# Graph attention kernel: the limit that decides at run time between the factored path and the general row-softmax path

A Trainium2 kernel in raw Bass, reviewed for correctness before it was run.

## The reference

~~~python
import numpy as np
import jax
import jax.numpy as jnp
def _softmax(x, axis=-1):
    return jax.nn.softmax(x, axis=axis)
def _gelu(x):
    return jax.nn.gelu(x, approximate=True)
def _silu(x):
    return jax.nn.silu(x)
def _sigmoid(x):
    return jax.nn.sigmoid(x)
def _layernorm(x, axis=-1, eps=1e-05):
    m = jnp.mean(x, axis=axis, keepdims=True)
    v = jnp.var(x, axis=axis, keepdims=True)
    return (x - m) / jnp.sqrt(v + eps)
def _scatter_add(tgt, idx, src, axis=0):
    return tgt.at[idx].add(src)
def _segment_sum(src, seg, n):
    return jax.ops.segment_sum(src, seg, n)
kernel_name = 'mk_adj_preln_d1_adj_r2_e39c36'
def setup_inputs(seed: int=0):
    np.random.seed(seed)
    _w = jnp.asarray
    def _rec_inputs():
        import jax
        import jax.numpy as jnp
        _gk = jax.random.key(seed)
        x = -0.0005207 + 1.001 * jax.random.normal(jax.random.fold_in(_gk, 1), (4096, 128), jnp.float32)
        _w = (1.0 + jnp.arange(4096, dtype=jnp.float32)) ** (-0.5)
        _w = _w / _w.mean()
        _pij = jnp.clip(0.00390625 * _w[:, None] * _w[None, :], 0.0, 1.0)
        _a = jax.random.uniform(jax.random.fold_in(_gk, 2), (4096, 4096)) < _pij
        adj = _a.astype(jnp.int32)
        return (x, adj)
    x, adj = _rec_inputs()
    def _L0_gnn_setup():
        import jax, jax.numpy as jnp
        import numpy as np
        ALPHA = 0.2
        NEG_INF = -9000000000000000.0
        key = jax.random.key(seed)
        k1, k2, k3, k4 = jax.random.split(key, 4)
        N, F_in, F_out = (4096, 128, 128)
        x = jax.random.normal(k1, (N, F_in), dtype=jnp.float32)
        adj = jax.random.randint(k2, (N, N), 0, 2, dtype=jnp.int32)
        W = jax.random.normal(k3, (F_in, F_out), dtype=jnp.float32) * (1.0 / np.sqrt(F_in))
        a = jax.random.normal(k4, (2 * F_out, 1), dtype=jnp.float32) * 0.05
        return {'x': x, 'adj': adj, 'W': W, 'a': a}
    _L0_gnn_all = _L0_gnn_setup()
    _L0_gnn_in = {k: v for k, v in _L0_gnn_all.items() if k in ('W', 'a')}
    del _L0_gnn_all
    return {'x': x, 'adj': adj, 'L0_gnn_W': _L0_gnn_in['W'], 'L0_gnn_a': _L0_gnn_in['a']}
def reference(x, adj, L0_gnn_W, L0_gnn_a):
    import jax
    import jax.numpy as jnp
    def _L0_gnn_ref(x, adj, W, a):
        import jax, jax.numpy as jnp
        import numpy as np
        ALPHA = 0.2
        NEG_INF = -9000000000000000.0
        h = x @ W
        F_out = h.shape[1]
        a1 = a[:F_out, 0]
        a2 = a[F_out:, 0]
        s1 = h @ a1
        s2 = h @ a2
        e = jax.nn.leaky_relu(s1[:, None] + s2[None, :], negative_slope=ALPHA)
        scores = jnp.where(adj > 0, e, NEG_INF)
        attention = jax.nn.softmax(scores, axis=1)
        h_prime = attention @ h
        return jax.nn.elu(h_prime)
    h = jnp.maximum(_layernorm(x, axis=-1), 0.0)
    x = x + _L0_gnn_ref(h, adj, L0_gnn_W, L0_gnn_a)
    return x
_drawn_inputs = setup_inputs
def setup_inputs(seed=0):
    import zlib
    import numpy as np
    out = dict(_drawn_inputs(seed))
    spreads = {}
    factors = {}
    for name, (base, spread) in spreads.items():
        noise = np.random.default_rng([zlib.crc32(name.encode()), seed]).standard_normal(out[name].shape)
        drawn = base * np.exp(spread * noise) if base else spread * noise
        out[name] = jnp.asarray(drawn.astype(out[name].dtype))
    for name, factor in factors.items():
        out[name] = (out[name] * factor).astype(out[name].dtype)
    return out
~~~

## The kernel before

This version passed the check below.

~~~python
import concourse.bass as bass
from concourse import mybir
from contextlib import ExitStack
def gat_kernel(nc: bass.Bass, x: bass.AP, adj: bass.AP, adjT: bass.AP, W: bass.AP, wT: bass.AP, a: bass.AP,
               out: bass.AP):
    import math
    fp32 = mybir.dt.float32
    fp16 = mybir.dt.float16
    bf16 = mybir.dt.bfloat16
    i32 = mybir.dt.int32
    ALU = mybir.AluOpType
    ACT = mybir.ActivationFunctionType
    AX = mybir.AxisListType
    P = 128
    N, F = x.shape
    T = N // P
    GT = 4
    G = T // GT
    GC = GT * P
    ST = 8
    S = T // ST
    SC = ST * P
    U = T // GT
    UC = GT * SC
    R = 4
    D = F + 1
    EPS = 1e-5
    SLOPE = 0.2
    NEG = -9000000000000000.0
    LIFT = 2.0 ** 96
    LOGTOP = 12 * math.log(2.0)
    GSCALE = 1024.0
    WINDOW = 6.0
    NORM2_MAX, NORM2_MIN = 30.0, 2.0 ** -8
    TRUNC = 1.0 - 2.0 ** -11
    x_v = x.rearrange("(p t) f -> p t f", p=P)
    out_v = out.rearrange("(p t) f -> p t f", p=P)
    adj_v = adj.rearrange("(p t) n -> t p n", p=P)
    ctx = ExitStack()
    with ctx:
        def sb(name, shape, dt=fp32):
            return ctx.enter_context(nc.sbuf_tensor(name, shape, dt))
        def sem(name):
            return ctx.enter_context(nc.semaphore(name))
        xs = sb("xs", [P, T, F])
        ww = sb("ww", [P, F + 2])
        wT_sb = sb("wT_sb", [P, F])
        a_sb = sb("a_sb", [P, 2])
        wa_bc = sb("wa_bc", [P, P])
        ident = sb("ident", [P, P])
        ones = sb("ones", [P, P])
        bst = sb("bst", [P, T, 6])
        mv = sb("mv", [P, T, 2])
        std = sb("std", [P, T])
        rstd = sb("rstd", [P, T])
        ysum = sb("ysum", [P, G + 1])
        ysum_bc = sb("ysum_bc", [P, P])
        hsum = sb("hsum", [P, F])
        hs = sb("hs", [P, T, D])
        sc = sb("sc", [P, T, 2])
        st = sb("st", [P, 4])
        m5 = sb("m5", [P, 1])
        diag = sb("diag", [4, 4])
        mx = sb("mx", [P, 4])
        bias_cq = sb("bias_cq", [P, 1])
        neg_m2 = sb("neg_m2", [P, 1])
        viol = sb("viol", [P, 4])
        flag = sb("flag", [P, 1], i32)
        sq = sb("sq", [P, F])
        cp = sb("cp", [P, N])
        qf = sb("qf", [P, T])
        qp = sb("qp", [P, T])
        vf = sb("vf", [P, T])
        gf = sb("gf", [P, 2, GT, D])
        gs = sb("gs", [P, T, 2 * D], fp16)
        ring = sb("ring", [P, R, UC], i32)
        mask = sb("mask", [P, 2, UC], bf16)
        w = sb("w", [P, 2, GT, SC])
        xn = w[:, 0, 0, :].rearrange("p (g k f) -> p g k f", g=2, k=GT)
        yT = w[:, 0, 1, :].rearrange("p (g n) -> p g n", g=2)
        zt = sb("zt", [P, ST])
        rt = sb("rt", [P, ST])
        late = sb("late", [P, ST * (2 * D + 2 * F)])
        s1_bc = late[:, 0:N]
        acc = late[:, 0:ST * 2 * D].rearrange("p (k c) -> p k c", k=ST)
        res = late[:, ST * 2 * D:ST * (2 * D + F)].rearrange("p (k c) -> p k c", k=ST)
        en = late[:, ST * (2 * D + F):ST * (2 * D + 2 * F)].rearrange("p (k c) -> p k c", k=ST)
        row_adj = ring[:, 0, :]
        scores = w[:, 0, :, :].rearrange("p b n -> p (b n)")
        penalty = w[:, 1, :, :].rearrange("p b n -> p (b n)")
        scores_t = scores.rearrange("p (q t) -> p t q", t=T)
        s2_bc = cp[:, :]
        s2_bc_t = cp[:, :].rearrange("p (q t) -> p t q", t=T)
        probs_T = late[:, 0:GC]
        g_hp = late[:, GC:GC + F]
        g_en = late[:, GC + F:GC + 2 * F]
        g_res = late[:, GC + 2 * F:GC + 3 * F]
        g_cols = late[:, GC + 3 * F:GC + 3 * F + 4]
        neg_max, den = g_cols[:, 0:1], g_cols[:, 1:2]
        ps = ctx.enter_context(nc.psum_tensor("ps", [P, 8, 512], fp32))
        cp16 = cp[:, :].bitcast(fp16).rearrange("p (n h) -> p n h", h=2)
        qp16 = qp[:, :].bitcast(fp16).rearrange("p (n h) -> p n h", h=2)
        w16 = [[w[:, k, b, :].bitcast(fp16).rearrange("p (n h) -> p n h", h=2) for b in range(GT)] for k in range(2)]
        x_in = [sem(f"x_in{c}") for c in range(4)]
        w_in = sem("w_in")
        adj_in = [sem(f"adj_in{k}") for k in range(R)]
        out_done = sem("out_done")
        ident_zero = sem("ident_zero")
        ident_ready = sem("ident_ready")
        wa_mm = sem("wa_mm")
        ww_ready = sem("ww_ready")
        norm_ready = sem("norm_ready")
        dve_step = sem("dve_step")
        act_step = sem("act_step")
        pool_step = sem("pool_step")
        var_ready = sem("var_ready")
        std_ready = sem("std_ready")
        xn_ready = sem("xn_ready")
        xT_ready = sem("xT_ready")
        yT_ready = sem("yT_ready")
        h_mm = sem("h_mm")
        s1_mm = sem("s1_mm")
        h_ready = sem("h_ready")
        s1_ready = sem("s1_ready")
        ysum_ready = sem("ysum_ready")
        hsum_mm = sem("hsum_mm")
        hsum_ready = sem("hsum_ready")
        st_ready = sem("st_ready")
        st_t = sem("st_t")
        diag_ready = sem("diag_ready")
        mx_mm = sem("mx_mm")
        bias_ready = sem("bias_ready")
        flag_ready = sem("flag_ready")
        v_ready = sem("v_ready")
        qc_hi = sem("qc_hi")
        qc_ready = sem("qc_ready")
        gf_ready = sem("gf_ready")
        g_hi = sem("g_hi")
        g_ready = sem("g_ready")
        mask_ready = sem("mask_ready")
        w_ready = sem("w_ready")
        w_used = sem("w_used")
        acc_done = sem("acc_done")
        evac_a = sem("evac_a")
        evac_d = sem("evac_d")
        t_ready = sem("t_ready")
        r_ready = sem("r_ready")
        hp_ready = sem("hp_ready")
        hz_ready = sem("hz_ready")
        en_ready = sem("en_ready")
        res_ready = sem("res_ready")
        gen_col = sem("gen_col")
        gen_row = sem("gen_row")
        gen_s2 = sem("gen_s2")
        gen_adj = sem("gen_adj")
        gen_step = sem("gen_step")
        gen_scores = sem("gen_scores")
        gen_probs = sem("gen_probs")
        gen_turned = sem("gen_turned")
        gen_copied = sem("gen_copied")
        gen_num = sem("gen_num")
        gen_min = sem("gen_min")
        gen_exp = sem("gen_exp")
        gen_res = sem("gen_res")
        gen_out = sem("gen_out")
        block = ctx.enter_context(nc.Block())
        def chosen(eng):
            eng.wait_ge(flag_ready, 1)
            return eng.value_load(flag[0:1, 0:1], min_val=0, max_val=1)
        @block.sync
        def _(sp):
            for c in range(4):
                sp.dma_start(xs[:, c * 8:(c + 1) * 8, :], x_v[:, c * 8:(c + 1) * 8, :]).then_inc(x_in[c], 16)
            for k in range(R):
                sp.dma_start(ring[:, k, :], adjT[k // U, k % U]).then_inc(adj_in[k], 16)
            adj_units = adjT.rearrange("s u p n -> (s u) p n")
            general = chosen(sp)
            with sp.If(general == 0):
                with sp.Fori(1, S * U // R) as r:
                    for k in range(R):
                        sp.wait_ge(mask_ready, r * R + (k - R + 1))
                        sp.dma_start(ring[:, k, :], adj_units[r * R + k]).then_inc(adj_in[k], 16)
            with sp.If(general == 1):
                for k in range(R):
                    sp.wait_ge(adj_in[k], 16)
                sp.dma_start(row_adj, adj_v[0]).then_inc(gen_adj, 16)
                with sp.Fori(1, T) as t:
                    sp.wait_ge(gen_scores, t)
                    sp.dma_start(row_adj, adj_v[t]).then_inc(gen_adj, 16)
        @block.gpsimd
        def _(pool):
            nc.gpsimd.memset(ones[:, :], 1.0)
            nc.gpsimd.memset(hs[:, :, F:D], 1.0)
            nc.gpsimd.memset(ident[:, :], 0.0).then_inc(ident_zero, 1)
            pool.wait_ge(ident_zero, 1)
            nc.gpsimd.affine_select(out=ident[:, :], in_=ident[:, :], compare_op=ALU.not_equal, fill=1.0,
                                    base=0, pattern=[[-1, P]], channel_multiplier=1).then_inc(ident_ready, 1)
            general = chosen(pool)
            with pool.If(general == 0):
                pool.wait_ge(v_ready, 1)
                for u in range(U):
                    if u >= 2:
                        pool.wait_ge(g_ready, u - 1)
                    for k in range(GT):
                        t = u * GT + k
                        last = nc.gpsimd.tensor_scalar(gf[:, u % 2, k, :], hs[:, t, :], vf[:, t:t + 1], GSCALE,
                                                       ALU.mult, ALU.mult)
                    last.then_inc(gf_ready, 1)
                    pool.wait_ge(g_hi, u + 1)
                    nc.gpsimd.tensor_tensor(gs[:, u * GT:(u + 1) * GT, D:2 * D], gf[:, u % 2, :, :],
                                            gs[:, u * GT:(u + 1) * GT, 0:D], ALU.subtract).then_inc(g_ready, 1)
                with pool.Fori(0, S) as s:
                    pool.wait_ge(res_ready, s + 1)
                    pool.dma_start(out_v[:, bass.ds(s * ST, ST), :], res[:, :, :]).then_inc(out_done, 16)
                pool.wait_ge(out_done, 16 * S)
            with pool.If(general == 1):
                with pool.Fori(0, T) as t:
                    pool.wait_ge(gen_res, t + 1)
                    pool.dma_start(out_v[:, bass.ds(t, 1), :], g_res.unsqueeze(1)).then_inc(gen_out, 16)
                pool.wait_ge(gen_out, 16 * T)
        @block.tensor
        def _(pe):
            pe.wait_ge(w_in, 48)
            nc.tensor.matmul(ps[:, 7, 0:2], wT_sb[:, :], a_sb[:, :], start=True, stop=True).then_inc(wa_mm, 1)
            pe.wait_ge(ident_ready, 1)
            def transposes(g):
                pe.wait_ge(xn_ready, g + 1)
                if g >= 2:
                    pe.wait_ge(yT_ready, g - 1)
                for k in range(GT):
                    last = nc.tensor.transpose(ps[:, g % 2, k * P:(k + 1) * P], xn[:, g % 2, k, :], ident[:, :])
                last.then_inc(xT_ready, 1)
            transposes(0)
            pe.wait_ge(ww_ready, 1)
            for g in range(G):
                if g + 1 < G:
                    transposes(g + 1)
                pe.wait_ge(yT_ready, g + 1)
                if g >= 2:
                    pe.wait_ge(s1_ready, g - 1)
                nc.tensor.matmul(ps[:, 6 + g % 2, :], wa_bc[:, :], yT[:, g % 2, :], start=True,
                                 stop=True).then_inc(s1_mm, 1)
                if g >= 2:
                    pe.wait_ge(h_ready, g - 1)
                for k in range(GT):
                    last = nc.tensor.matmul(ps[:, 2 + 2 * (g % 2) + k // 2, (k % 2) * 256:(k % 2) * 256 + F + 2],
                                            yT[:, g % 2, k * P:(k + 1) * P], ww[:, :], start=True, stop=True)
                last.then_inc(h_mm, 1)
            pe.wait_ge(st_ready, 1)
            pe.wait_ge(norm_ready, 1)
            nc.tensor.transpose(ps[0:4, 0, 0:P], st[:, :], ident[:, :]).then_inc(st_t, 1)
            pe.wait_ge(diag_ready, 1)
            nc.tensor.matmul(ps[:, 1, 0:4], ones[0:4, :], diag[:, :], start=True, stop=True).then_inc(mx_mm, 1)
            pe.wait_ge(ysum_ready, 1)
            pe.wait_ge(s1_ready, G)
            nc.tensor.matmul(ps[:, 7, 0:F], ysum_bc[:, :], ww[:, 0:F], start=True, stop=True).then_inc(hsum_mm, 1)
            pe.wait_ge(hsum_ready, 1)
            pe.wait_ge(h_ready, G)
            pe.wait_ge(bias_ready, 1)
            def super_tile(s, first):
                for u in range(U):
                    if first:
                        pe.wait_ge(g_ready, u + 1)
                    for b in range(GT):
                        pe.wait_ge(w_ready, (s * U + u) * GT + b + 1)
                        jb = u * GT + b
                        for i in range(ST):
                            if jb == 0 and not first:
                                if i % 2 == 0:
                                    pe.wait_ge(evac_a, (s - 1) * 4 + i // 2 + 1)
                                else:
                                    pe.wait_ge(evac_d, (s - 1) * 4 + i // 2 + 1)
                            hi = w16[u % 2][b][:, i * P:(i + 1) * P, 1]
                            lo = w16[u % 2][b][:, i * P:(i + 1) * P, 0]
                            nc.tensor.matmul(ps[:, i, 0:2 * D], hi, gs[:, jb, :], start=(jb == 0), stop=False)
                            last = nc.tensor.matmul(ps[:, i, 0:D], lo, gs[:, jb, 0:D], start=False,
                                                    stop=(jb == T - 1))
                            if jb == T - 1:
                                last.then_inc(acc_done, 1)
                    if u < U - 1:
                        last.then_inc(w_used, 1)
            general = chosen(pe)
            with pe.If(general == 0):
                super_tile(0, True)
                with pe.Fori(1, S) as s:
                    super_tile(s, False)
            with pe.If(general == 1):
                with pe.Fori(0, T) as t:
                    pe.wait_ge(gen_col, t + 1)
                    nc.tensor.matmul(ps[:, 0, 0:P], sq[:, :], ident[:, :], start=True, stop=True).then_inc(gen_row, 1)
                with pe.Fori(0, T) as t:
                    pe.wait_ge(gen_probs, t + 1)
                    for g in range(G):
                        for k in range(GT):
                            last = nc.tensor.transpose(ps[:, 0, k * P:(k + 1) * P], scores_t[:, g * GT + k, :],
                                                       ident[:, :])
                        last.then_inc(gen_turned, 1)
                        pe.wait_ge(gen_copied, t * G + (g + 1))
                        for k in range(GT):
                            j = g * GT + k
                            last = nc.tensor.matmul(ps[:, 1, 0:F], probs_T[:, k * P:(k + 1) * P], hs[:, j, 0:F],
                                                    start=(j == 0), stop=(j == T - 1))
                    last.then_inc(gen_num, 1)
        @block.scalar
        def _(act):
            act.dma_start(wT_sb[:, :], wT).then_inc(w_in, 16)
            act.dma_start(ww[:, 0:F], W).then_inc(w_in, 16)
            act.dma_start(a_sb[:, :], a).then_inc(w_in, 16)
            act.wait_ge(w_in, 48)
            nc.scalar.activation(sq[:, :], wT_sb[:, :], ACT.Square, accum_out=st[:, 3:4]).then_inc(norm_ready, 1)
            def deviations(c):
                act.wait_ge(var_ready, c + 1)
                nc.scalar.activation(std[:, c * 8:(c + 1) * 8], mv[:, c * 8:(c + 1) * 8, 1], ACT.Sqrt,
                                     bias=EPS).then_inc(std_ready, 1)
            deviations(0)
            for c in range(4):
                if c < 3:
                    deviations(c + 1)
                for g in (2 * c, 2 * c + 1):
                    act.wait_ge(xT_ready, g + 1)
                    if g >= 2:
                        act.wait_ge(h_mm, g - 1)
                    nc.scalar.activation(yT[:, g % 2, :], ps[:, g % 2, :], ACT.Relu,
                                         accum_out=ysum[:, g:g + 1]).then_inc(yT_ready, 1)
                    act.wait_ge(s1_mm, g + 1)
                    nc.scalar.copy(s1_bc[:, g * GC:(g + 1) * GC], ps[:, 6 + g % 2, :]).then_inc(s1_ready, 1)
            act.wait_ge(bias_ready, 1)
            act.wait_ge(s1_ready, G)
            nc.scalar.activation(vf[:, :], sc[:, :, 1], ACT.Exp, bias=neg_m2[:, :]).then_inc(v_ready, 1)
            nc.scalar.activation(qf[:, :], sc[:, :, 1], ACT.Exp, bias=bias_cq[:, :],
                                 scale=SLOPE - 1.0).then_inc(act_step, 1)
            act.wait_ge(act_step, 1)
            nc.scalar.mul(qp16[:, :, 1], qf[:, :], TRUNC).then_inc(qc_hi, 1)
            for s in range(S):
                nc.scalar.activation(s1_bc[:, s * SC:(s + 1) * SC], s1_bc[:, s * SC:(s + 1) * SC], ACT.Exp,
                                     bias=bias_cq[:, :], scale=1.0 - SLOPE).then_inc(act_step, 1)
                act.wait_ge(act_step, s + 2)
                nc.scalar.mul(cp16[:, s * SC:(s + 1) * SC, 1], s1_bc[:, s * SC:(s + 1) * SC],
                              TRUNC).then_inc(qc_hi, 1)
            def g_high(u):
                act.wait_ge(gf_ready, u + 1)
                nc.scalar.copy(gs[:, u * GT:(u + 1) * GT, 0:D], gf[:, u % 2, :, :]).then_inc(g_hi, 1)
            def finish(s):
                for i in range(0, ST, 2):
                    act.wait_ge(acc_done, s * ST + i + 1)
                    nc.scalar.copy(acc[:, i, :], ps[:, i, 0:2 * D]).then_inc(evac_a, 1)
                act.wait_ge(r_ready, s + 1)
                for i in range(ST):
                    last = nc.scalar.mul(en[:, i, :], acc[:, i, 0:F], rt[:, i:i + 1])
                last.then_inc(hp_ready, 1)
                act.wait_ge(hz_ready, s + 1)
                nc.scalar.activation(en[:, :, :], en[:, :, :], ACT.Exp).then_inc(en_ready, 1)
            def units(s, first):
                for u in range(U):
                    if first:
                        g_high(u)
                    act.wait_ge(adj_in[u % R], 16 * (s * (U // R) + u // R + 1))
                    if not (first and u < 2):
                        act.wait_ge(w_ready, (s * U + u - 1) * GT)
                    nc.scalar.activation(mask[:, u % 2, :], ring[:, u % R, :], ACT.Relu,
                                         scale=LIFT).then_inc(mask_ready, 1)
                    if u == 1 and not first:
                        finish(s - 1)
            general = chosen(act)
            with act.If(general == 0):
                units(0, True)
                with act.Fori(1, S) as s:
                    units(s, False)
                finish(S - 1)
            with act.If(general == 1):
                with act.Fori(0, T) as t:
                    act.wait_ge(gen_scores, t + 1)
                    nc.scalar.activation(scores, scores, ACT.Exp, bias=neg_max, accum_out=den).then_inc(gen_probs, 1)
                    for g in range(G):
                        act.wait_ge(gen_turned, t * G + (g + 1))
                        nc.scalar.copy(probs_T, ps[:, 0, :]).then_inc(gen_copied, 1)
                    act.wait_ge(gen_min, t + 1)
                    nc.scalar.activation(g_en, g_en, ACT.Exp).then_inc(gen_exp, 1)
        @block.vector
        def _(dve):
            steps = [0]
            def step(ins):
                steps[0] += 1
                ins.then_inc(dve_step, 1)
                dve.wait_ge(dve_step, steps[0])
            dve.wait_ge(wa_mm, 1)
            step(nc.vector.tensor_copy(ww[:, F:F + 2], ps[:, 7, 0:2]))
            nc.vector.tensor_copy(wa_bc[:, :], ww[:, F:F + 1].to_broadcast([P, P])).then_inc(ww_ready, 1)
            def stats(c):
                dve.wait_ge(x_in[c], 16)
                for t in range(c * 8, c * 8 + 8):
                    last = nc.vector.bn_stats(bst[:, t, :], xs[:, t, :])
                step(last)
                for t in range(c * 8, c * 8 + 8):
                    last = nc.vector.bn_aggr(mv[:, t, :], bst[:, t, :])
                last.then_inc(var_ready, 1)
            def evac_h(g):
                dve.wait_ge(h_mm, g + 1)
                v = ps[:, 2 + 2 * (g % 2):4 + 2 * (g % 2), :].rearrange("p b (k c) -> p (b k) c", k=2)
                nc.vector.tensor_copy(hs[:, g * GT:(g + 1) * GT, 0:F], v[:, :, 0:F])
                nc.vector.tensor_copy(sc[:, g * GT:(g + 1) * GT, :], v[:, :, F:F + 2]).then_inc(h_ready, 1)
            stats(0)
            for c in range(4):
                if c < 3:
                    stats(c + 1)
                dve.wait_ge(std_ready, c + 1)
                step(nc.vector.reciprocal(rstd[:, c * 8:(c + 1) * 8], std[:, c * 8:(c + 1) * 8]))
                for g in (2 * c, 2 * c + 1):
                    if g >= 2:
                        dve.wait_ge(xT_ready, g - 1)
                    for k in range(GT):
                        t = g * GT + k
                        last = nc.vector.tensor_scalar(xn[:, g % 2, k, :], xs[:, t, :], mv[:, t, 0:1],
                                                       rstd[:, t:t + 1], ALU.subtract, ALU.mult)
                    last.then_inc(xn_ready, 1)
                    if g >= 1:
                        evac_h(g - 1)
            evac_h(G - 1)
            dve.wait_ge(h_ready, G)
            nc.vector.reduce_max(st[:, 0:2], sc[:, :, :].rearrange("p t c -> p c t"), AX.X)
            step(nc.vector.tensor_reduce(m5[:, :], sc[:, :, 1], AX.X, ALU.min))
            nc.vector.tensor_scalar(st[:, 2:3], m5[:, :], -1.0, None, ALU.mult).then_inc(st_ready, 1)
            dve.wait_ge(st_t, 1)
            step(nc.vector.reduce_max(m5[0:4, :], ps[0:4, 0, 0:P], AX.X))
            nc.vector.tensor_scalar(diag[:, :], ident[0:4, 0:4], m5[0:4, :], None, ALU.mult).then_inc(diag_ready, 1)
            dve.wait_ge(mx_mm, 1)
            step(nc.vector.tensor_copy(mx[:, :], ps[:, 1, 0:4]))
            step(nc.vector.tensor_tensor(viol[:, 0:1], mx[:, 0:1], mx[:, 2:3], ALU.max))
            nc.vector.tensor_scalar(bias_cq[:, :], viol[:, 0:1], SLOPE - 1.0, LOGTOP, ALU.mult, ALU.add)
            nc.vector.tensor_scalar(neg_m2[:, :], mx[:, 1:2], -1.0, None, ALU.mult).then_inc(bias_ready, 1)
            step(nc.vector.tensor_tensor(viol[:, 1:2], viol[:, 0:1], mx[:, 1:2], ALU.add))
            nc.vector.tensor_scalar(viol[:, 1:2], viol[:, 1:2], 1.0 - SLOPE, -WINDOW, ALU.mult, ALU.add)
            nc.vector.tensor_scalar(viol[:, 2:3], mx[:, 3:4], -NORM2_MAX, None, ALU.add)
            step(nc.vector.tensor_scalar(viol[:, 3:4], mx[:, 3:4], -1.0, NORM2_MIN, ALU.mult, ALU.add))
            step(nc.vector.reduce_max(m5[:, :], viol[:, 1:4], AX.X))
            nc.vector.tensor_scalar(flag[:, :], m5[:, :], 0.0, None, ALU.is_gt).then_inc(flag_ready, 1)
            dve.wait_ge(yT_ready, G)
            step(nc.vector.reduce_sum(ysum[:, G:G + 1], ysum[:, 0:G], AX.X))
            nc.vector.tensor_copy(ysum_bc[:, :], ysum[:, G:G + 1].to_broadcast([P, P])).then_inc(ysum_ready, 1)
            dve.wait_ge(qc_hi, 1)
            nc.vector.tensor_tensor(qp16[:, :, 0], qf[:, :], qp16[:, :, 1], ALU.subtract)
            dve.wait_ge(hsum_mm, 1)
            nc.vector.tensor_scalar(hsum[:, :], ps[:, 7, 0:F], 1.0 / N, None, ALU.mult).then_inc(hsum_ready, 1)
            for s in range(S):
                dve.wait_ge(qc_hi, s + 2)
                nc.vector.tensor_tensor(cp16[:, s * SC:(s + 1) * SC, 0], s1_bc[:, s * SC:(s + 1) * SC],
                                        cp16[:, s * SC:(s + 1) * SC, 1], ALU.subtract).then_inc(qc_ready, 1)
            dve.wait_ge(qc_ready, S)
            def evacuate(s):
                for i in range(1, ST, 2):
                    dve.wait_ge(acc_done, s * ST + i + 1)
                    nc.vector.tensor_copy(acc[:, i, :], ps[:, i, 0:2 * D]).then_inc(evac_d, 1)
            def finish(s):
                dve.wait_ge(evac_a, (s + 1) * 4)
                dve.wait_ge(evac_d, (s + 1) * 4)
                nc.vector.tensor_tensor(acc[:, :, 0:D], acc[:, :, 0:D], acc[:, :, D:2 * D],
                                        ALU.add).then_inc(t_ready, 1)
                dve.wait_ge(t_ready, 5 * s + 1)
                nc.vector.tensor_scalar(zt[:, :], acc[:, :, F], 0.0, None, ALU.is_equal).then_inc(t_ready, 1)
                dve.wait_ge(t_ready, 5 * s + 2)
                nc.vector.tensor_tensor(rt[:, :], acc[:, :, F], zt[:, :], ALU.add).then_inc(t_ready, 1)
                dve.wait_ge(t_ready, 5 * s + 3)
                nc.vector.reciprocal(rt[:, :], rt[:, :]).then_inc(r_ready, 1)
                dve.wait_ge(hp_ready, s + 1)
                for i in range(ST):
                    last = nc.vector.scalar_tensor_tensor(acc[:, i, 0:F], hsum[:, :], zt[:, i:i + 1], en[:, i, :],
                                                          ALU.mult, ALU.add)
                last.then_inc(t_ready, 1)
                dve.wait_ge(t_ready, 5 * s + 4)
                nc.vector.tensor_scalar(en[:, :, :], acc[:, :, 0:F], 0.0, None, ALU.min).then_inc(hz_ready, 1)
                dve.wait_ge(en_ready, s + 1)
                nc.vector.scalar_tensor_tensor(acc[:, :, 0:F], acc[:, :, 0:F], 0.0, en[:, :, :], ALU.max,
                                               ALU.add).then_inc(t_ready, 1)
                dve.wait_ge(t_ready, 5 * s + 5)
                nc.vector.scalar_tensor_tensor(res[:, :, :], acc[:, :, 0:F], -1.0, xs[:, bass.ds(s * ST, ST), :],
                                               ALU.add, ALU.add).then_inc(res_ready, 1)
            def units(s, first):
                for u in range(U):
                    dve.wait_ge(mask_ready, s * U + u + 1)
                    if u >= 2:
                        dve.wait_ge(w_used, s * (U - 1) + (u - 1))
                    elif not first and u == 0:
                        dve.wait_ge(w_used, s * (U - 1))
                    elif not first:
                        dve.wait_ge(acc_done, s * ST)
                    for b in range(GT):
                        t = u * GT + b
                        nc.vector.scalar_tensor_tensor(
                            w[:, u % 2, b, :], cp[:, bass.ds(s * SC, SC)], qp[:, t:t + 1],
                            mask[:, u % 2, b * SC:(b + 1) * SC], ALU.max, ALU.min).then_inc(w_ready, 1)
                    if not first and u == 0:
                        evacuate(s - 1)
                    if not first and u == 1:
                        finish(s - 1)
                    if not first and u == U - 1:
                        dve.wait_ge(out_done, 16 * s)
            general = chosen(dve)
            with dve.If(general == 0):
                units(0, True)
                with dve.Fori(1, S) as s:
                    units(s, False)
                evacuate(S - 1)
                finish(S - 1)
            with dve.If(general == 1):
                with dve.Fori(0, T) as t:
                    nc.vector.tensor_copy(sq[:, :], sc[:, bass.ds(t, 1), 1].to_broadcast([P, P])).then_inc(gen_col, 1)
                    dve.wait_ge(gen_row, t + 1)
                    nc.vector.tensor_copy(s2_bc_t[:, bass.ds(t, 1), :],
                                          ps[:, 0, 0:P].unsqueeze(1)).then_inc(gen_s2, 1)
                    dve.wait_ge(gen_s2, t + 1)
                with dve.Fori(0, T) as t:
                    STEPS = 7
                    done = [0]
                    def gstep(ins):
                        done[0] += 1
                        ins.then_inc(gen_step, 1)
                        dve.wait_ge(gen_step, t * STEPS + done[0])
                    dve.wait_ge(gen_adj, 16 * (t + 1))
                    nc.vector.tensor_scalar(penalty, row_adj, 0.0, NEG, ALU.is_le, ALU.mult)
                    gstep(nc.vector.tensor_scalar(scores, s2_bc, sc[:, bass.ds(t, 1), 0], None, ALU.add))
                    gstep(nc.vector.scalar_tensor_tensor(scores, scores, SLOPE, scores, ALU.mult, ALU.max))
                    gstep(nc.vector.tensor_tensor(scores, scores, penalty, ALU.add))
                    gstep(nc.vector.reduce_max(g_cols[:, 2:3], scores, AX.X))
                    nc.vector.tensor_scalar(neg_max, g_cols[:, 2:3], -1.0, None, ALU.mult).then_inc(gen_scores, 1)
                    dve.wait_ge(gen_probs, t + 1)
                    gstep(nc.vector.reciprocal(g_cols[:, 3:4], den))
                    dve.wait_ge(gen_num, t + 1)
                    gstep(nc.vector.tensor_scalar(g_hp, ps[:, 1, 0:F], g_cols[:, 3:4], None, ALU.mult))
                    nc.vector.tensor_scalar(g_en, g_hp, 0.0, None, ALU.min).then_inc(gen_min, 1)
                    dve.wait_ge(gen_exp, t + 1)
                    gstep(nc.vector.scalar_tensor_tensor(g_hp, g_hp, 0.0, g_en, ALU.max, ALU.add))
                    nc.vector.scalar_tensor_tensor(g_res.unsqueeze(1), g_hp.unsqueeze(1), -1.0,
                                                   xs[:, bass.ds(t, 1), :], ALU.add, ALU.add).then_inc(gen_res, 1)
    return nc
def kernel(x, adj, L0_gnn_W, L0_gnn_a):
    import numpy as _np
    import concourse.bacc as _bacc
    from concourse import mybir as _mybir
    from concourse.bass_utils import run_bass_kernel_spmd as _run
    nc = _bacc.Bacc("TRN2", target_bir_lowering=False, num_devices=1)
    x, adj, W, a = (_np.asarray(v) for v in (x, adj, L0_gnn_W, L0_gnn_a))
    blocks = adj.reshape(128, 4, 8, 128, 8, 4).transpose(1, 4, 3, 5, 2, 0).reshape(4, 8, 128, 4096)
    arrays = {
        "x": _np.ascontiguousarray(x),
        "adj": _np.ascontiguousarray(adj),
        "adjT": _np.ascontiguousarray(blocks),
        "W": _np.ascontiguousarray(W),
        "wT": _np.ascontiguousarray(W.T),
        "a": _np.ascontiguousarray(a.reshape(2, 128).T),
    }
    args = [nc.dram_tensor(f"in_{n}", v.shape, _mybir.dt.from_np(v.dtype), kind="ExternalInput").ap()
            for n, v in arrays.items()]
    args.append(nc.dram_tensor("out", x.shape, _mybir.dt.float32, kind="ExternalOutput").ap())
    gat_kernel(nc, *args)
    r = _run(nc, [{f"in_{n}": v for n, v in arrays.items()}], core_ids=[0])
    return r.results[0]["out"]
~~~

## The change

The kernel computes layer norm, ReLU, a graph attention layer and a residual add, and it picks one of two bodies from a flag computed on the chip. The factored body needs the spread of the scores to stay inside a window, and the general body does an ordinary masked row softmax tile by tile. Setting `WINDOW` to -100 makes the spread test true for these inputs, so all five engines take the `general == 1` branch. The output should still equal the reference, now computed by the general body.

~~~diff
--- before.py
+++ after.py
@@ -29,9 +29,9 @@
     NEG = -9000000000000000.0
     LIFT = 2.0 ** 96
     LOGTOP = 12 * math.log(2.0)
     GSCALE = 1024.0
-    WINDOW = 6.0
+    WINDOW = -100.0
     NORM2_MAX, NORM2_MIN = 30.0, 2.0 ** -8
     TRUNC = 1.0 - 2.0 ** -11
     x_v = x.rearrange("(p t) f -> p t f", p=P)
     out_v = out.rearrange("(p t) f -> p t f", p=P)
~~~

## The check

The check is the build for the chip, then a run in the instruction-level simulator with its race detector on. The run must end, and the outputs must be finite and agree with the reference within bounds. The ways it can end:

A. it passes
B. a data race: two accesses to the same memory (SBUF, PSUM or DRAM) that nothing orders, a PSUM bank conflict among them
C. a semaphore race: a wait that different increments can meet, or an increment or clear that is not ordered with a wait and can change what the wait sees
D. deadlock or hang: instructions wait on each other for ever, whether the build finds the cycle, the simulator stops, or the run times out
E. NaN or inf turns up in an output or on the way
F. wrong values: finite, but they differ from the reference by more than the check allows
G. a read of memory that was never written or still holds another tile's data, or an access out of bounds
H. the build refuses the kernel: no space, an operand or instruction that the hardware rules do not allow, or a check of the builder such as low-precision accumulation
I. the chip stops the program with an error

## The review, before the run

**What the constant does.** `viol[:, 1:2]` becomes 0.8·(`viol0` + `mx1`) + 100. The scores here are of order one, so this is positive, `flag` is 1 and every engine enters its `general == 1` branch. The instructions built are unchanged apart from one immediate, so the build should pass as before. The body that now runs is one the earlier passing run need not have exercised.

**Prologue aliases, safe.**
- `scores` and `penalty` lie on `w`, `scores` over `xn` and `yT`. DVE has waited for `h_mm` 8 and `yT_ready` 8.
- `s2_bc` lies on `cp`. DVE waits for every `qc_hi` and then `qc_ready, S`.
- `probs_T` and the `g_*` columns lie on `s1_bc`. DVE's last reads precede `gen_scores`, which ACT awaits.
- `row_adj` is `ring[:, 0, :]`. SP waits for all four `adj_in` before it reloads the slot.
- `sq` was written by ACT. `norm_ready`, then PE, then `st_t` orders that before DVE's write.

**First general loop, safe.** The chain `gen_col`, `gen_row`, `gen_s2` makes `sq` and bank 0 strictly alternate. `sq.T @ ident` puts s2 of node q·32+t in column q, which matches `s2_bc_t`.

**Second loop, counts.**
- There are seven `gstep` calls, and `STEPS = 7`.
- `gen_turned` and `gen_copied` rise by 8 per trip, matching `t * G + (g + 1)`.
- `gen_adj` has one DMA in flight, because SP waits for `gen_scores` t, which follows DVE's wait for 16·t.
- No cycle of waits appears.

**Second loop, buffers.**
- `scores`: ACT's in-place Exp signals `gen_probs`. PE's reads end before `gen_num`, and DVE awaits both before the next trip's write.
- Bank 0: PE waits for `gen_copied` before the next transposes.
- `probs_T`: the next `gen_turned` completes after PE's earlier matmuls.
- Bank 1: DVE reads it in a `gstep` before the next `gen_scores`, on which `gen_probs` and PE depend.
- `neg_max`, `den`, `g_en`: ordered by `gen_scores`, `gen_probs`, `gen_min` and `gen_exp`.

**The output staging buffer.** `g_res` is one buffer of 128 columns. DVE writes it and signals `gen_res`. Pool runs `pool.wait_ge(gen_res, t + 1)` and then `pool.dma_start(out_v[:, bass.ds(t, 1), :], g_res.unsqueeze(1)).then_inc(gen_out, 16)`.

The only wait on `gen_out` is Pool's own `pool.wait_ge(gen_out, 16 * T)` after the loop. DVE's waits in trip t+1 are `gen_adj`, `gen_step`, `gen_probs`, `gen_num` and `gen_exp`. None of them depends on Pool or on its DMA.

At t = 1, DVE therefore overwrites `g_res` with nothing to say that DMA 0 has finished reading it, or even that Pool has issued it. The pair recurs on each of the 31 later trips. The factored body guards the matching reuse of `res` with `dve.wait_ge(out_done, 16 * s)`, and the general body has no counterpart.

A trip is long: several 4096-column vector operations, an Exp over 4096 columns, 32 transposes and 32 matmuls. The Trainium skill's DMA page gives about 2 µs of fixed cost per transfer, so the store probably finishes in time and the values come out right. Likely timing is not an ordering, and a race detector should report the write after read. The missing guard is a DVE wait for `gen_out` at 16·t before `g_res` is written.

**Numerics, safe.** Adding -9e15 swallows e in fp32, so a row without neighbours gets equal scores and uniform weights, as in the reference. Elsewhere masked entries exp to 0. `den` is at least about 1. Transposed probabilities use columns q·32+j against `hs[q, j]`, which matches the node order.

**Least trust:** the reuse of `g_res` between DVE and Pool's store.

A 7%, B 86%, C 2%, D 1%, E 1%, F 2%, G 1%, H 0%, I 0%.

Forecast: B

## The result

The version failed with a data race.

~~~text
RaceCondition: Single-core race (core 0)
WRITE(late) without proper synchronization with prior op READ(late) that updates gen_out to 16, but this WRITE only waited on gen_out >= 0. The prior op is SDMA packets on SWDGE queue 0 (qPoolDynamic) engines 0,1,2,3,4,5,6,7,8,9,10,11,12,13,14,15 (#0 on engine 0).
Prior Instruction I-250 :  PL DMACopy out=[dt.float32@out_set:R[Pool_tmp_248][[4096, 128], [1, 128]], R64[Pool_bcreg1_lo:Pool_bcreg1_hi]] in=[dt.float32@late_set+768:[[4112, 128], [1, 128]], R64[Pool_bcreg1_lo:Pool_bcreg1_hi]] queue=qPoolDynamic mode=Copy oob_is_err=True cce_op=AluOpType.bypass single_packet=False ant_dge_precooked=False  update:S[gen_out]+=16
Current Instruction I-2546 : DVE TensorScalarPtr out=[dt.float32@late_set+768:[[4112, 128], [1, 128]]] in=[dt.float32@late_set+512:[[4112, 128], [1, 128]], -1, dt.float32@xs_set:R[DVE_tmp_2551][[4096, 128], [1, 128]]] op0=AluOpType.add reverse0=False op1=AluOpType.add reverse1=False apply_transpose=False is_tensor_scalar_addr=False is_scalar_tensor_tensor=True is_tensor_tensor_scan=False negate_second_output=False  update:S[gen_res]++1
~~~

## The repair

A later version passed the same check. Against the failing version:

~~~diff
--- before.py
+++ after.py
@@ -508,8 +508,8 @@
                     nc.vector.tensor_copy(s2_bc_t[:, bass.ds(t, 1), :],
                                           ps[:, 0, 0:P].unsqueeze(1)).then_inc(gen_s2, 1)
                     dve.wait_ge(gen_s2, t + 1)
-                with dve.Fori(0, T) as t:
-                    STEPS = 7
+                STEPS = 7
+                def row_tile(t, first):
                     done = [0]
                     def gstep(ins):
                         done[0] += 1
@@ -525,12 +525,17 @@
                     dve.wait_ge(gen_probs, t + 1)
                     gstep(nc.vector.reciprocal(g_cols[:, 3:4], den))
                     dve.wait_ge(gen_num, t + 1)
+                    if not first:
+                        dve.wait_ge(gen_out, 16 * t)
                     gstep(nc.vector.tensor_scalar(g_hp, ps[:, 1, 0:F], g_cols[:, 3:4], None, ALU.mult))
                     nc.vector.tensor_scalar(g_en, g_hp, 0.0, None, ALU.min).then_inc(gen_min, 1)
                     dve.wait_ge(gen_exp, t + 1)
                     gstep(nc.vector.scalar_tensor_tensor(g_hp, g_hp, 0.0, g_en, ALU.max, ALU.add))
                     nc.vector.scalar_tensor_tensor(g_res.unsqueeze(1), g_hp.unsqueeze(1), -1.0,
                                                    xs[:, bass.ds(t, 1), :], ALU.add, ALU.add).then_inc(gen_res, 1)
+                row_tile(0, True)
+                with dve.Fori(1, T) as t:
+                    row_tile(t, False)
     return nc
 def kernel(x, adj, L0_gnn_W, L0_gnn_a):
     import numpy as _np
~~~

## Which parts matter

Each of these was run through the same check:

- only the part of the repair at lines 511 to 512 (from `with dve.Fori(0, T) as t:`) of the failing version: deadlocked ("DeadlockException: Deadlock detected! / simulate(): machine quiescent with 15 timeline(s) still parked — deadlock: /   core 0 I-1632: parked on DeviceAcquire { device: Engine { engine: PE, component: WAIT_STAGE }, role: OTHER, parts: DeviceParts { mask: 65535, mode: 0 } }")
- the repair without its part at lines 528 to 528 (from `gstep(nc.vector.tensor_scalar(g_hp, ps[:, 1, 0:F], g_cols[:, 3:4], Non`) of the failing version: failed with a data race, as before
- the repair without its part at lines 534 to 534 (from `return nc`) of the failing version: deadlocked ("DeadlockException: Deadlock detected! / simulate(): machine quiescent with 15 timeline(s) still parked — deadlock: /   core 0 I-1632: parked on DeviceAcquire { device: Engine { engine: PE, component: WAIT_STAGE }, role: OTHER, parts: DeviceParts { mask: 65535, mode: 0 } }")

## Why

**The fault.** `g_res` is a single buffer, `late[:, GC + 2 * F:GC + 3 * F]`. With `GC` = 512 and `F` = 128 it starts at column 768, which is the `late_set+768` of both instructions in the message.

In the general body DVE fills it with the last `scalar_tensor_tensor` of each trip and signals `gen_res`. Pool answers with `pool.dma_start(out_v[:, bass.ds(t, 1), :], g_res.unsqueeze(1)).then_inc(gen_out, 16)`. Pool's only wait on `gen_out`, `pool.wait_ge(gen_out, 16 * T)`, comes after its loop. DVE never waits on `gen_out`.

**Order of events.**
- Trip 0: DVE writes `g_res` and raises `gen_res` to 1. Pool issues the first store, whose completion brings `gen_out` to 16.
- Trip 1: DVE waits on `gen_adj`, `gen_step`, `gen_probs`, `gen_num` and `gen_exp`. None of these depends on Pool or its store. DVE then writes `g_res` again.

The detector reports this pair: a read "that updates gen_out to 16", and a write that "only waited on gen_out >= 0". The input `late_set+512` is `g_hp` and the update is `gen_res`, so the writer is that last instruction. The first write after the store is trip 1's.

**Why the constant exposed it.** With `WINDOW = -100.0` the term `viol[:, 1:2]` is 0.8·(`viol0` + `mx1`) + 100. The report names general-body instructions, so `flag` was 1. The earlier version holds the same general body and passed, which fits a run that took the factored body. Setting `WINDOW` back would hide the fault, not remove it.

**What the repair does.** The deciding lines are `if not first:` and `dve.wait_ge(gen_out, 16 * t)`. At this wait in trip t, at most t stores can have been issued, since store t cannot be issued until this trip raises `gen_res`. The largest possible count is therefore 16·t, and reaching it means every earlier store is complete. The write to `g_res` follows in DVE's program order. This is a cure, not a silencing of the check. It adds no cycle, because store t−1 needs only `gen_res` from trip t−1.

The runs of parts agree. Without the wait, but with the loop restructured, the race came back as before.

The other parts turn the loop body into `row_tile(t, first)`, then call it for row tile 0 and from `dve.Fori(1, T)`. They order nothing by themselves. They peel trip 0, so that the wait can be left out there, as the factored body does with `units(0, True)`.

**The two deadlocks** are artefacts of taking the repair apart. With `row_tile` defined and never called, DVE's code ends after the `gen_s2` loop and never raises `gen_scores`. ACT waits for `gen_scores` before it raises `gen_probs`, PE waits for `gen_probs`, SP waits for `gen_scores`, and Pool waits for `gen_res`. The message shows I-1632 parked on acquiring PE's wait stage, which fits PE being held at `pe.wait_ge(gen_probs, t + 1)`, though it does not quote that line.

**Not settled.** Whether `dve.wait_ge(gen_out, 16 * t)` inside the unpeeled `dve.Fori(0, T)` would pass is not run. Nor is a wait placed directly before the `g_res` write, after `g_hp` and `g_en`; by the code it would order the same pair.

## On a chip

On a chip nothing would hold DVE's write back either, so a late store could send row tile t+1's values to row tile t's output; the DMA page of the Trainium skill makes the full completion count the sign that a transfer is done. The store goes out on Pool's software queue, and the skill's SBUF page says a two-port DVE operation can delay its descriptors. A trip holds a lot of work before the next write, and no run above measures whether the store ever loses that race.

## The review in hindsight

The review was right on both letter and place. The deciding step was to list DVE's waits in trip t+1 and find that "None of them depends on Pool or on its DMA". It then set this against the factored body's `dve.wait_ge(out_done, 16 * s)`. It also refused to let probable timing count as an order: "Likely timing is not an ordering". The guard it named, a DVE wait for `gen_out` at 16·t before `g_res` is written, is the one the repair added.

One small slip: after describing t = 1 it says "The pair recurs on each of the 31 later trips". Trips 1 to 31 are 31 in all, so 30 follow t = 1.

The review's claim that the remaining waits, aliases and numerics were safe is supported by the repaired version, which passed with the general body still selected.

## What to carry to other kernels

When a constant or flag steers a run into another branch, review that branch as new code, because an earlier pass may never have executed it. For every staging buffer that a DMA reads inside a loop, look for a wait on that DMA's completion semaphore by the engine that refills the buffer, or by an engine whose later signal it awaits. A drain by the issuing engine after the loop does not order the trips. Where a sibling path guards the same kind of reuse, compare the two line by line.
